# A change to a kernel

A Trainium2 kernel in raw Bass. Each change is traced through the code before it is run; then its result is given, and at the end why.

## The inputs

From the reference program:

~~~python
kernel_name = 'mk_cond_seq_d1_seqx_r4_0b3fc7'
_drawn_inputs = setup_inputs
def setup_inputs(seed: int=0):
    np.random.seed(seed)
    _w = jnp.asarray
    def _rec_inputs():
        import jax
        import jax.numpy as jnp
        _rk = jax.random.key(seed)
        x = -0.0003929 + 0.9999 * jax.random.normal(jax.random.fold_in(_rk, 1), (128, 64, 256), jnp.float32)
        _lenS = 64 - jax.random.randint(jax.random.fold_in(_rk, 7), (128,), 0, max(1, 64 // 4) + 1, jnp.int32)
        _lenS2 = 64 - jax.random.randint(jax.random.fold_in(_rk, 8), (128,), 0, max(1, 64 // 4) + 1, jnp.int32)
        cond_256 = -0.0209273 + 1.04763 * jax.random.normal(jax.random.fold_in(_rk, 11), (128, 64), jnp.float32)
        return (x, cond_256)
    x, cond_256 = _rec_inputs()
    def _L0_cond_setup():
        import jax, jax.numpy as jnp
        import numpy as np
        EPS = 1e-06
        def act_quant(x):
            scale = 127.0 / jnp.clip(jnp.max(jnp.abs(x), axis=-1, keepdims=True), 1e-05, None)
            return jnp.clip(jnp.round(x * scale), -128.0, 127.0) / scale
        def weight_quant(w):
            scale = 1.0 / jnp.clip(jnp.mean(jnp.abs(w)), 1e-05, None)
            return jnp.clip(jnp.round(w * scale), -1.0, 1.0) / scale
        key = jax.random.key(seed)
        k0, k1, k2, k3, k4 = jax.random.split(key, 5)
        B, S, D, FF, C = (4, 1024, 256, 1024, 64)
        return {'x': jax.random.normal(k0, (B, S, D), jnp.float32), 'cond': jax.random.normal(k1, (B, C), jnp.float32), 'norm_w': jax.random.normal(k2, (D, C), jnp.float32) * 0.02, 'up_w': jax.random.normal(k3, (2 * FF, D), jnp.float32) * 0.02, 'down_w': jax.random.normal(k4, (D, FF), jnp.float32) * 0.02}
    _L0_cond_all = _L0_cond_setup()
    _L0_cond_in = {k: v for k, v in _L0_cond_all.items() if k in ('norm_w', 'up_w', 'down_w')}
    del _L0_cond_all
    return {'x': x, 'cond_256': cond_256, 'L0_cond_norm_w': _L0_cond_in['norm_w'], 'L0_cond_up_w': _L0_cond_in['up_w'], 'L0_cond_down_w': _L0_cond_in['down_w']}
def setup_inputs(seed=0):
    import zlib
    import numpy as np
    out = dict(_drawn_inputs(seed))
    spreads = {}
    factors = {'cond_256': 8.0, 'L0_cond_norm_w': 8.0}
    for name, (base, spread) in spreads.items():
        noise = np.random.default_rng([zlib.crc32(name.encode()), seed]).standard_normal(out[name].shape)
        drawn = base * np.exp(spread * noise) if base else spread * noise
        out[name] = jnp.asarray(drawn.astype(out[name].dtype))
    for name, factor in factors.items():
        out[name] = (out[name] * factor).astype(out[name].dtype)
    return out
~~~

## The kernel

This version passes the check below. Parts that the changes do not touch are left out, as marked.

~~~python
import concourse.bass as bass
from concourse import mybir
from contextlib import ExitStack
def cond_bitlinear_ffn(nc: bass.Bass, x, cond_norm, up_wT, down_wT, out):
    fp32, fp16, bf16 = mybir.dt.float32, mybir.dt.float16, mybir.dt.bfloat16
    int16, int32 = mybir.dt.int16, mybir.dt.int32
    ALU, ACT, AX = mybir.AluOpType, mybir.ActivationFunctionType, mybir.AxisListType
    P = 128
    B, S, D = x.shape
    C = cond_norm.shape[0]
    FF = down_wT.shape[0]
    KD = D // P
    NF = FF // P
    NG = 4
    TOK = NG * P
    NT = B * S // TOK
    G = NT * NG
    BT = TOK // S
    SP_B = P // BT
    CW = 512
    NJ = FF // CW
    VAL, GATE = 0, 1
    AHEAD = 2
    F32G = 2
    XS, HS, QS, US, HA = 6, 3, 6, 3, 4
    DEQ, YS, LATE = 16, 4, 5
    W0, W1 = 8, 60
    NP = (W1 - W0) // 2
    NB = KD * 2
    EPS = 1e-6
    QMIN = 1e-5
    TINY = 1e-30
    TOP, H_ROOM = 2.0 ** 10, 2.0 ** -2
    EXP_BITS = 0x7F800000
    x_tiles = x.rearrange("b s d -> (b s) d").rearrange("(t p n) d -> t p (n d)", p=P, n=NG)
    out_tiles = out.rearrange("b s d -> (b s) d").rearrange("(t p n) d -> t p (n d)", p=P, n=NG)
    def quantised(g):
        return max(0, min(G, g - (2 if g < 20 else 1 if g < W1 + 2 else 0)))
    def downed(g):
        behind = 5 if g < 10 else 4 if g < 24 else 3 if g < G else 0
        return max(0, min(G, g - behind))
    def paired(g):
        return W0 <= g < W1
    def hcount(g):
        return g + 1 - F32G if g < W0 else W0 - F32G + g - W1 + 1
    def hgroup(i):
        return i + F32G if i < W0 - F32G else W1 + i - (W0 - F32G)
    def last_unit(place):
        return NJ * W0 - 1 - (NJ * W0 - 1 - place) % US
    def vals(g, j):
        if g < W0:
            return NJ * g + j + 1
        if g < W1:
            return NJ * W0 + g - W0 + 1
        return NJ * W0 + W1 - W0 + NJ * (g - W1) + j + 1
    def hs(g, j):
        if g < W0:
            return NJ * g + j + 1
        if g < W1:
            return NJ * W0 + 3 * ((g - W0) // 2) + (3 if j else 1 + (g - W0) % 2)
        return NJ * W0 + 3 * NP + NJ * (g - W1) + j + 1
    scale_dram = nc.dram_tensor("scale_dram", [B, D], fp32).ap()
    ctx = ExitStack()
    with ctx:
        def sb(name, shape, dt):
            return ctx.enter_context(nc.sbuf_tensor(name, shape, dt))
        def pb(name, shape, dt=fp32):
            return ctx.enter_context(nc.psum_tensor(name, shape, dt))
        def sem(name):
            return ctx.enter_context(nc.semaphore(name))
        ident = sb("ident", [P, P], fp32)
        ident_bf = sb("ident_bf", [P, P], bf16)
        ones = sb("ones", [P, P], fp32)
        half_neg = sb("half_neg", [P, NG], fp32)
        eps = sb("eps", [P, NG], fp32)
        table = sb("table", [P, 1], fp32)
        cn_sb = sb("cn_sb", [C, B + D], fp32)
        cond_sb, norm_sb = cn_sb[:, 0:B], cn_sb[:, B:B + D]
        scaleT = sb("scaleT", [P, KD, BT], fp32)
        hT32 = sb("hT32", [P, F32G, KD, P], fp32)
        cond_rep = sb("cond_rep", [C, BT, SP_B], fp32)
        scale_nat = sb("scale_nat", [P, D], fp32)
        scale_tok = sb("scale_tok", [P, 2, D], fp32)
        maxima = sb("maxima", [P, 1 + 2 * NJ], fp32)
        chunk_max = sb("chunk_max", [P, 2], fp32)
        top = sb("top", [4, NJ], fp32)
        top_low = sb("top_low", [4, NJ], fp32)
        top_pow = sb("top_pow", [4, NJ], fp32)
        top_diag = sb("top_diag", [4, NJ, 4], fp32)
        power = sb("power", [P, 1 + 2 * NJ], fp32)
        recip = sb("recip", [P, 1 + 2 * NJ], fp32)
        comp = sb("comp", [P, NJ, 2], fp32)
        w_in = sb("w_in", [P, NJ, 2, KD, CW], fp32)
        w_hi = sb("w_hi", [P, NJ, 2, KD, CW], fp16)
        w_lo = sb("w_lo", [P, NJ, 2, KD, CW], fp16)
        wt_raw = w_in[:, 0, :, :, :].rearrange("p s k c -> p (s k) c")
        wt_full = w_in[:, 1, :, :, :].rearrange("p s k c -> p (s k) c")
        dw = sb("dw", [P, NF, D], fp32)
        dw_abs = sb("dw_abs", [P, NF, D], bf16)
        dw_int = sb("dw_int", [P, NF, D], int16)
        dw_q = sb("dw_q", [P, NF, D], bf16)
        dsum = sb("dsum", [P, 1], fp32)
        dmean = sb("dmean", [P, 1], fp32)
        drec = sb("drec", [P, 1], fp32)
        dmean127 = sb("dmean127", [P, 1], fp32)
        x_sb = sb("x_sb", [P, XS, NG, D], fp32)
        squares_out = sb("squares_out", [P, 2, NG, D], bf16)
        msq = sb("msq", [P, 2, NG], fp32)
        msq_eps = sb("msq_eps", [P, 2, NG], fp32)
        rms = sb("rms", [P, 2, NG], fp32)
        rms_s = sb("rms_s", [P, 2, NG], fp32)
        h = sb("h", [P, 2, D], fp32)
        h_hl = sb("h_hl", [P, 2, 2, D], fp16)
        hp = sb("hp", [P, 2, 2, NB, P], fp32)
        hp_hl = sb("hp_hl", [P, 2, 2, 2, NB, P], fp16)
        hpT = sb("hpT", [P, 2, 2, 2, NB, P], fp16)
        wt_hi = sb("wt_hi", [P, 4, CW], fp16)
        wt_lo = sb("wt_lo", [P, 4, CW], fp16)
        u_two = sb("u_two", [P, CW], fp32)
        u_three = sb("u_three", [P, CW], fp32)
        val_one = sb("val_one", [P, CW], fp32)
        val_two = sb("val_two", [P, CW], fp32)
        hT = sb("hT", [P, HS, 2, KD, P], fp16)
        gel = sb("gel", [P, US + 1, CW], fp32)
        act_h = sb("act_h", [P, HA, NJ, CW], fp32)
        tmax = sb("tmax", [P, 2], fp32)
        tmax_last = sb("tmax_last", [P, 4], fp32)
        tclip = sb("tclip", [P, 2], fp32)
        trec = sb("trec", [P, 2], fp32)
        trec127 = sb("trec127", [P, 2], fp32)
        deq = sb("deq", [P, DEQ], fp32)
        q_int = sb("q_int", [P, 2, FF], int16)
        q_bf = sb("q_bf", [P, 2, FF], bf16)
        qT = sb("qT", [P, QS, NF, P], bf16)
        y_sc = sb("y_sc", [P, YS, D], fp32)
        y_out = sb("y_out", [P, 2, NG, D], fp32)
        ps_gate = [pb(f"ps_gate{i}", [P, CW]) for i in range(US)]
        ps_val = [pb(f"ps_val{i}", [P, CW]) for i in range(US)]
        ps_y = [pb(f"ps_y{i}", [P, CW]) for i in range(2)]
        ps_chainU, ps_one, ps_two = ps_gate[2], ps_gate[1], ps_val[2]
        ps_awake, ps_scaleT, ps_rep = ps_gate[2], ps_val[2], ps_val[2]
        ps_xT, ps_nat, ps_chain = ps_y[0], ps_y[1], ps_y[1]
        cond_loaded = sem("cond_loaded")
        w_loaded = [[sem(f"w_loaded{j}{s}") for s in range(2)] for j in range(NJ)]
        dw_loaded = sem("dw_loaded")
        x_first = [sem(f"x_first{i}") for i in range(F32G)]
        x_loaded = [sem(f"x_loaded{i}") for i in range(XS)]
        scale_stored = sem("scale_stored")
        scale_loaded = [sem(f"scale_loaded{i}") for i in range(2)]
        hT_loaded = [sem(f"hT_loaded{i}") for i in range(HS)]
# ... lines 151 to 223 left out
        def _(sp):
            def load_w(j, s):
                sp.dma_start(w_in[:, j, s, :, :], up_wT[:, j, s, :, :]).then_inc(w_loaded[j][s], 16)
            def load_x(t):
                if t >= XS:
                    sp.wait_ge(y_summed, NG * (t - XS + 1))
                sp.dma_start(x_sb[:, t % XS, :, :].rearrange("p n d -> p (n d)"), x_tiles[t, :, :])\
                    .then_inc(x_loaded[t % XS], 16)
            def load_scale(t):
                if t == 1:
                    sp.wait_ge(scale_stored, 16)
                if t >= 2:
                    last = NG * (t - 1) - 1
                    if paired(last):
                        sp.wait_ge(pair_mul, last - W0 + 1)
                    else:
                        sp.wait_ge(hmul_ready, hcount(last))
                rows = scale_dram[BT * t:BT * (t + 1), :].unsqueeze(1).broadcast_to([BT, SP_B, D])
                sp.dma_start(scale_tok[:, t % 2, :], rows).then_inc(scale_loaded[t % 2], 16)
            def turn_h(g):
                i = hcount(g) - 1
                sp.wait_ge(lo_ready, hcount(g))
                if i >= HS:
                    sp.wait_ge(val_ready, vals(hgroup(i - HS), NJ - 1))
                sp.dma_start_transpose(out=hT[:, i % HS, :, :, :].rearrange("p s k t -> p (s k) t"),
                                       in_=h_hl[:, g % 2, :, :].rearrange("p s d -> p (s d)"))\
                    .then_inc(hT_loaded[i % HS], 16)
            def turn_pair(i, part):
                sp.wait_ge(pair_lo, 2 * i + part + 1)
                if i >= 2:
                    sp.wait_ge(two_ready, 2 * (i - 1))
                sp.dma_start_transpose(out=hpT[:, i % 2, part, :, :, :].rearrange("p s b t -> p (s b) t"),
                                       in_=hp_hl[:, i % 2, part, :, :, :].rearrange("p s b t -> p (s b t)"))\
                    .then_inc((own_loaded, sums_loaded)[part][i % 2], 16)
            def turn_q(g):
                sp.wait_ge(q_ready, g + 1)
                if g >= QS:
                    sp.wait_ge(y_ready, g - QS + 1)
                sp.dma_start_transpose(out=qT[:, g % QS, :, :], in_=q_bf[:, g % 2, :])\
                    .then_inc(qT_loaded[g % QS], 16)
            def store(t):
                sp.wait_ge(y_summed, NG * (t + 1))
                sp.dma_start(out_tiles[t, :, :], y_out[:, t % 2, :, :].rearrange("p n d -> p (n d)"))\
                    .then_inc(y_stored[t % 2], 16)
# ... lines 268 to 282 left out
            def loads(g):
                t, n = g // NG, g % NG
                if n == (0 if paired(g) else 2) and t + 2 < NT:
                    load_scale(t + 2)
                if g in (4, 6, 9):
                    load_x({4: 3, 6: 4, 9: 5}[g])
                done, before = downed(g - 2) // NG, downed(g - 3) // NG
                for i in range(before, min(done, NT - 1)):
                    store(i)
                    if i + XS < NT:
                        load_x(i + XS)
            def turn_quantised(g):
                for i in range(quantised(g - 1), min(quantised(g), G - 1)):
                    turn_q(i)
            for g in range(F32G, W0):
                if g + AHEAD < W0:
                    turn_h(g + AHEAD)
                elif g + 1 == W0:
                    turn_pair(0, 0)
                    turn_pair(0, 1)
# ... lines 303 to 314 left out
                loads(g)
                turn_quantised(g)
                loads(g + 1)
            turn_quantised(W1 - 1)
            for g in range(W1, G + 2):
                if g + AHEAD < G:
                    turn_h(g + AHEAD)
                turn_quantised(g)
                loads(g)
            for n in range(NG):
                if n < NG - 1:
                    sp.wait_ge(y_summed, NG * (NT - 1) + n + 1)
                else:
                    sp.wait_ge(last_y, 1)
                sp.dma_start(out_tiles[NT - 1, :, n * D:(n + 1) * D], y_out[:, (NT - 1) % 2, n, :])\
                    .then_inc(y_stored[(NT - 1) % 2], 16)
            sp.wait_ge(y_stored[0], 16 * (NT // 2))
            sp.wait_ge(y_stored[1], 16 * (NT // 2 - 1 + NG))
        @block.gpsimd
        def _(pool):
            def rms_of(t, lo=0, hi=NG):
                i = t + 1 if t or lo else 0
                pool.wait_ge(msq_ready, i + 1)
                nc.gpsimd.tensor_tensor(msq_eps[:, t % 2, lo:hi], msq[:, t % 2, lo:hi], eps[:, lo:hi], ALU.add)\
                    .then_inc(rms_step, 1)
                pool.wait_ge(rms_step, i + 1)
                if t >= 2:
                    pool.wait_ge(rms_s_ready, t - 1)
                if t == 2:
                    pool.wait_ge(h_ready, NJ * F32G)
                nc.gpsimd.tensor_tensor(rms[:, t % 2, lo:hi], msq_eps[:, t % 2, lo:hi], half_neg[:, lo:hi], ALU.pow)\
                    .then_inc(rms_ready, 1)
            def low_part(g):
                pool.wait_ge(hi_ready, hcount(g))
                nc.gpsimd.tensor_tensor(h_hl[:, g % 2, 1, :], h[:, g % 2, :], h_hl[:, g % 2, 0, :], ALU.subtract)\
                    .then_inc(lo_ready, 1)
            def pair_sums(i):
                pool.wait_ge(pair_mul, 2 * i + 2)
                if i >= 2:
                    pool.wait_ge(pair_lo, 2 * (i - 1))
                own, sums = hp[:, i % 2, 0, :, :], hp[:, i % 2, 1, :, :]
                nc.gpsimd.tensor_tensor(sums[:, 0, :], own[:, 2, :], own[:, 3, :], ALU.add).then_inc(pair_sum, 1)
                nc.gpsimd.tensor_tensor(sums[:, 2, :], own[:, 0, :], own[:, 2, :], ALU.subtract).then_inc(pair_sum, 1)
                pool.wait_ge(pair_sum, 4 * i + 1)
                nc.gpsimd.tensor_tensor(sums[:, 1, :], sums[:, 0, :], own[:, 0, :], ALU.subtract).then_inc(pair_sum, 1)
                pool.wait_ge(pair_sum, 4 * i + 3)
                nc.gpsimd.tensor_tensor(sums[:, 3, :], own[:, 1, :], sums[:, 1, :], ALU.subtract).then_inc(pair_sum, 1)
            def pair_low(i, part):
                pool.wait_ge(pair_hi, 2 * i + part + 1)
                nc.gpsimd.tensor_tensor(hp_hl[:, i % 2, part, 1, :, :], hp[:, i % 2, part, :, :],
                                        hp_hl[:, i % 2, part, 0, :, :], ALU.subtract).then_inc(pair_lo, 1)
            def pair_second(i):
                g = W0 + 2 * i + 1
                pool.wait_ge(val_added, 2 * i + 1)
                pool.wait_ge(gelu_ready, NJ * (g + 1))
                pool.wait_ge(qint_ready, g - HA + 1)
                nc.gpsimd.tensor_tensor(act_h[:, g % HA, 1, :], val_two[:, :], gel[:, US, :], ALU.mult)\
                    .then_inc(pair_h, 1)
            def weight_sum(n):
                if n == 0:
                    pool.wait_ge(wlo_ready, 2)
                    pool.wait_ge(whi_ready, 2)
                    pool.wait_ge(val_ready, NJ * F32G)
                    pool.wait_ge(w_loaded[1][GATE], 16)
                    pool.wait_ge(w_loaded[1][VAL], 16)
                if n % 2 == 1:
                    pool.wait_ge(wt_sum, n)
                left, right = ((w_in[:, 1, VAL, 0, :], w_in[:, 1, GATE, 0, :]), (w_in[:, 1, VAL, 1, :], wt_raw[:, 0, :]),
                               (w_in[:, 1, VAL, 1, :], w_in[:, 1, VAL, 0, :]), (w_in[:, 1, GATE, 1, :], wt_raw[:, 1, :]))[n]
                nc.gpsimd.tensor_tensor(wt_raw[:, n, :], left, right, ALU.subtract).then_inc(wt_sum, 1)
            def weight_sum_low(n):
                pool.wait_ge(wt_scaled, n + 1)
                nc.gpsimd.tensor_tensor(wt_lo[:, n, :], wt_full[:, n, :], wt_hi[:, n, :], ALU.subtract).then_inc(wt_ready, 1)
            def sum_y(g):
                t, n = g // NG, g % NG
                if n == 0 and t >= 2:
                    pool.wait_ge(y_stored[t % 2], 16 * (t // 2))
                if g >= G - LATE:
                    pool.wait_ge(q_ready, G)
                pool.wait_ge(y_scaled, g + 1)
                nc.gpsimd.tensor_tensor(y_out[:, t % 2, n, :], y_sc[:, g % YS, :], x_sb[:, t % XS, n, :], ALU.add)\
                    .then_inc(y_summed, 1)
            nc.gpsimd.memset(half_neg[:, :], -0.5).then_inc(const_ready, 1)
            nc.gpsimd.memset(eps[:, :], EPS).then_inc(const_ready, 1)
            nc.gpsimd.memset(ident[:, :], 0.0).then_inc(const_ready, 1)
            nc.gpsimd.memset(ones[:, :], 1.0).then_inc(const_ready, 1)
            pool.wait_ge(const_ready, 4)
            nc.gpsimd.affine_select(out=ident[:, :], in_=ident[:, :], compare_op=ALU.not_equal, fill=1.0,
                                    base=0, pattern=[[-1, P]], channel_multiplier=1).then_inc(const_ready, 1)
            nc.gpsimd.memset(tmax_last[:, :], QMIN).then_inc(identb_ready, 1)
            pool.wait_ge(const_ready, 5)
            nc.gpsimd.tensor_copy(ident_bf[:, :], ident[:, :]).then_inc(identb_ready, 1)
            rms_of(0, 0, F32G)
            rms_of(0, F32G, NG)
            low_part(2)
            low_part(3)
            rms_of(1)
            def sum_downed(g):
                for i in range(downed(g - 2), min(downed(g - 1), G - 1)):
                    sum_y(i)
            def next_rms(g):
                if g % NG == 1 and g // NG + 1 < NT:
                    rms_of(g // NG + 1)
            for g in range(F32G, W0):
                if g + AHEAD < W0:
                    low_part(g + AHEAD)
                else:
                    pair_sums(g + AHEAD - W0)
                    pair_low(g + AHEAD - W0, 0)
                    pair_low(g + AHEAD - W0, 1)
                sum_downed(g)
                next_rms(g)
                if g < 6:
                    weight_sum(g - 2)
                if g == 5:
                    weight_sum_low(0)
                if g >= 6:
                    weight_sum_low(g - 5)
            weight_sum_low(3)
            rms_of(W0 // NG + 1)
            for i in range(NP):
                g = W0 + 2 * i
                if i >= 1:
                    pair_second(i - 1)
                sum_downed(g)
                if i + 2 < NP:
                    pair_sums(i + 2)
                    pair_low(i + 2, 0)
                    pair_low(i + 2, 1)
                elif i + 2 == NP:
                    low_part(W1)
                    low_part(W1 + 1)
                if g % NG == 2 and g // NG + 2 < NT:
                    rms_of(g // NG + 2)
                sum_downed(g + 1)
            pair_second(NP - 1)
            for g in range(W1, G + 2):
                if g + AHEAD < G:
                    low_part(g + AHEAD)
                sum_downed(g)
        @block.scalar
        def _(act):
            def square(t, n):
                if t == 0 and n < F32G:
                    act.wait_ge(x_first[n], 16)
                elif n == 0 or (t == 0 and n == F32G):
                    act.wait_ge(x_loaded[t % XS], 16 * (t // XS + 1))
                if n == 0 and t >= 2:
                    act.wait_ge(rms_ready, t)
                return nc.scalar.activation(squares_out[:, t % 2, n, :], x_sb[:, t % XS, n, :], ACT.Square,
                                            scale=D ** -0.5, accum_out=msq[:, t % 2, n:n + 1])
            def high_part(g):
                i = hcount(g) - 1
                act.wait_ge(hmul_ready, hcount(g))
                if i >= 2:
                    act.wait_ge(hT_loaded[(i - 2) % HS], 16 * ((i - 2) // HS + 1))
                nc.scalar.copy(h_hl[:, g % 2, 0, :], h[:, g % 2, :]).then_inc(hi_ready, 1)
            def w_high(j):
                act.wait_ge(recip_ready, 1 + j)
                for s in (GATE, VAL):
                    col = 1 + 2 * j + (s if j == 0 else 0)
                    nc.scalar.activation(w_hi[:, j, s, :, :], w_in[:, j, s, :, :], ACT.Copy,
                                         scale=recip[:, col:col + 1]).then_inc(whi_ready, 1)
            def gelu(u):
                g, j = u // NJ, u % NJ
                if g < F32G:
                    act.wait_ge(rms_ready, 1)
                    scale = rms[:, 0, g:g + 1]
                else:
                    scale = comp[:, j, GATE:GATE + 1]
                if g == F32G:
                    act.wait_ge(comp_ready, j + 1)
                if u >= NJ * W1:
                    before = ((W1 - 2, 0), (W1 - 1, 0), (W1 - 2, 1))[u % US] if u < NJ * W1 + US else divmod(u - US, NJ)
                    act.wait_ge(h_ready, hs(*before))
                elif u >= US:
                    act.wait_ge(h_ready, u - US + 1)
                act.wait_ge(gate_ready, u + 1)
                nc.scalar.activation(gel[:, u % US, :], ps_gate[u % US][:, :], ACT.Gelu, scale=scale)\
                    .then_inc(gelu_ready, 1)
            def pair_high(i, part):
                if part == 0:
                    act.wait_ge(pair_mul, 2 * i + 2)
                else:
                    act.wait_ge(pair_sum, 4 * i + 4)
                if i >= 2:
                    act.wait_ge((own_loaded, sums_loaded)[part][i % 2], 16 * (i // 2))
                nc.scalar.copy(hp_hl[:, i % 2, part, 0, :, :], hp[:, i % 2, part, :, :]).then_inc(pair_hi, 1)
            def pair_copy(i, n):
                act.wait_ge(u_ready, 3 * i + n + 1)
                if n == 0:
                    act.wait_ge(gelu_ready, NJ * W0 + 4 * i - (2 if i else 0))
                    nc.scalar.copy(ps_one[:, :], ps_chainU[:, :]).then_inc(u_copied, 1)
                else:
                    if i >= 1:
                        act.wait_ge(val_added, 2 * i if n == 1 else 2 * i - 1)
                    nc.scalar.activation((u_two, u_three)[n - 1][:, :], ps_chainU[:, :], ACT.Copy, scale=comp[:, 1, VAL:VAL + 1])\
                        .then_inc(u_copied, 1)
            def pair_gelu(i, n):
                u, g = NJ * W0 + 4 * i + n, W0 + 2 * i + n // 2
                place = (0, 2, 1, US)[n]
                if n == 3:
                    if i >= 1:
                        act.wait_ge(pair_h, i)
                elif i >= 1:
                    act.wait_ge(h_ready, hs(g - 2, n % 2))
                else:
                    act.wait_ge(h_ready, last_unit(place) + 1)
                act.wait_ge(gate_ready, u + 1)
                bank = (ps_gate[0], ps_one, ps_gate[0], ps_chainU)[n]
                nc.scalar.activation(gel[:, place, :], bank[:, :], ACT.Gelu, scale=comp[:, n % 2, GATE:GATE + 1])\
                    .then_inc(gelu_ready, 1)
            def pair_quantise(g):
                act.wait_ge(trec127_ready, g - W0 + 4)
                act.wait_ge(q_ready, g - 1)
                nc.scalar.activation(q_int[:, g % 2, :], act_h[:, g % HA, :, :].rearrange("p j c -> p (j c)"), ACT.Copy,
                                     scale=trec127[:, g % 2:g % 2 + 1]).then_inc(qint_ready, 1)
            def weight_sum_high(n):
                act.wait_ge(wt_sum, n + 1)
                nc.scalar.activation(wt_hi[:, n, :], wt_raw[:, n, :], ACT.Copy, scale=recip[:, 3:4]).then_inc(wt_hi_ready, 1)
            def weight_sum_full(n):
                if n == 0:
                    act.wait_ge(wt_sum, 4)
                    act.wait_ge(wlo_ready, 4)
                    act.wait_ge(whi_ready, 4)
                nc.scalar.activation(wt_full[:, n, :], wt_raw[:, n, :], ACT.Copy, scale=recip[:, 3:4]).then_inc(wt_scaled, 1)
            def last_take():
                act.wait_ge(last_turned[0], 1)
                nc.scalar.copy(qT[:, (G - 1) % QS, 0:NF // NJ, :].rearrange("p f t -> p (f t)"),
                               ps_gate[2][:, :].bitcast(bf16)[:, 0:CW]).then_inc(last_qT[0], 1)
            def scale_y(g):
                if g >= YS:
                    act.wait_ge(y_summed, g - YS + 1)
                act.wait_ge(deq_ready, g + 1)
                act.wait_ge(y_ready, g + 1)
                nc.scalar.activation(y_sc[:, g % YS, :], ps_y[g % 2][:, 0:D], ACT.Copy,
                                     scale=deq[:, g % DEQ:g % DEQ + 1]).then_inc(y_scaled, 1)
            for n in range(F32G):
                nc.scalar.dma_start(x_sb[:, 0, n, :], x_tiles[0, :, n * D:(n + 1) * D]).then_inc(x_first[n], 16)
            act.wait_ge(const_ready, 1)
            nc.scalar.activation(table[:, :], half_neg[:, 0:1], ACT.Gelu).then_inc(table_ready, 1)
            square(0, 0)
            square(0, 1).then_inc(msq_ready, 1)
            square(0, 2)
            square(0, 3).then_inc(msq_ready, 1)
            gelu(0)
            gelu(1)
            w_high(0)
            high_part(2)
            square(1, 0)
            square(1, 1)
            gelu(2)
            high_part(3)
            square(1, 2)
            square(1, 3).then_inc(msq_ready, 1)
            w_high(1)
            def scale_downed(g):
                for i in range(downed(g - 2), min(downed(g - 1), G - 1)):
                    if i == G - 2:
                        last_take()
                    scale_y(i)
            def squares(t, n):
                if 2 <= t < NT:
                    square(t, n)
                    ins = square(t, n + 1)
                    if n == 2:
                        ins.then_inc(msq_ready, 1)
            for g in range(F32G, W0):
                gelu(NJ * g - 1)
                if g + AHEAD < W0:
                    high_part(g + AHEAD)
                else:
                    pair_high(g + AHEAD - W0, 0)
                scale_downed(g)
                if g == 3:
                    act.wait_ge(dw_loaded, 16)
                    nc.scalar.activation(dw_abs[:, :, :], dw[:, :, :], ACT.Abs, accum_out=dsum[:, :])\
                        .then_inc(dsum_ready, 1)
                if g == 5:
                    act.wait_ge(drec_ready, 1)
                    nc.scalar.activation(dw_int[:, :, :], dw[:, :, :], ACT.Copy, scale=drec[:, 0:1])\
                        .then_inc(dwint_ready, 1)
                if 3 <= g < 7:
                    weight_sum_high(g - 3)
                if g >= 6:
                    weight_sum_full(2 * (g - 6))
                    weight_sum_full(2 * (g - 6) + 1)
                if g % NG < 2:
                    squares(g // NG + 1, 2 * (g % NG))
                elif g + 2 >= W0:
                    squares(W0 // NG + 1, 2 * (g + 2 - W0))
                    pair_high(g + 2 - W0, 1)
                gelu(NJ * g)
            gelu(NJ * W0 - 1)
            for i in range(NP):
                g = W0 + 2 * i
                pair_copy(i, 0)
                scale_downed(g)
                pair_gelu(i, 0)
                pair_copy(i, 1)
                for n in range(quantised(g - 1), quantised(g)):
                    pair_quantise(n)
                pair_gelu(i, 1)
                pair_copy(i, 2)
                squares(g // NG + 2, g % NG)
                if i + 2 < NP:
                    pair_high(i + 2, 0)
                elif i + 2 == NP:
                    high_part(W1)
                pair_gelu(i, 2)
                pair_gelu(i, 3)
                if i + 2 < NP:
                    pair_high(i + 2, 1)
                elif i + 2 == NP:
                    high_part(W1 + 1)
                scale_downed(g + 1)
                for n in range(quantised(g), quantised(g + 1)):
                    pair_quantise(n)
            for g in range(W1, G + 2):
                if W1 < g <= G:
                    gelu(NJ * g - 1)
                if g + AHEAD < G:
                    high_part(g + AHEAD)
                scale_downed(g)
                if g < G:
                    gelu(NJ * g)
        @block.vector
        def _(dve):
            count = [0]
            def chain(ins):
                count[0] += 1
                ins.then_inc(setup_step, 1)
                dve.wait_ge(setup_step, count[0])
            def power_of_two(i, lo, hi):
                n = hi - lo
                dve.wait_ge(row_ready, i + 1)
                chain(nc.vector.tensor_reduce(top[0:n, i:i + 1], ps_chain[0:n, 0:P], AX.X, ALU.max))
                chain(nc.vector.tensor_scalar(top_low[0:n, i:i + 1], top[0:n, i:i + 1], TINY, 1.0 / TOP, ALU.max, ALU.mult))
                chain(nc.vector.tensor_scalar(top_pow[0:n, i:i + 1].bitcast(int32), top_low[0:n, i:i + 1].bitcast(int32),
                                              EXP_BITS, None, ALU.bitwise_and))
                nc.vector.tensor_scalar(top_diag[0:n, i, 0:n], ident[0:n, 0:n], top_pow[0:n, i:i + 1], None, ALU.mult)\
                    .then_inc(top_ready, 1)
            def take_power(i, lo, hi):
                dve.wait_ge(spread_ready, i + 1)
                nc.vector.reciprocal(recip[:, lo:hi], ps_chain[:, P:P + hi - lo]).then_inc(recip_ready, 1)
                chain(nc.vector.tensor_copy(power[:, lo:hi], ps_chain[:, P:P + hi - lo]))
            def weight_comp(j):
                lo = 1 + 2 * j
                both = power[:, lo:lo + 2] if j == 0 else power[:, lo:lo + 1].broadcast_to([P, 2])
                nc.vector.tensor_scalar(comp[:, j, :], both, power[:, 0:1], 1.0 / H_ROOM, ALU.mult, ALU.mult)\
                    .then_inc(comp_ready, 1)
            def first_scale():
                dve.wait_ge(scaleT_summed, 1)
                nc.vector.tensor_scalar(scaleT[:, :, :].rearrange("p k b -> p (k b)"), ps_scaleT[:, 0:KD * BT], 1.0, None,
                                        ALU.add).then_inc(scaleT_ready, 1)
                dve.wait_ge(scaleT_ready, 1)
            def take_xT(g):
                dve.wait_ge(xT_turned, g + 1)
                nc.vector.tensor_tensor(hT32[:, g, :, :].rearrange("p k (b s) -> p (k b) s", s=SP_B),
                                        ps_xT[:, 0:D].rearrange("p (c s) -> p c s", s=SP_B),
                                        scaleT[:, :, :].rearrange("p k b -> p (k b)").unsqueeze(2)
                                        .broadcast_to([P, KD * BT, SP_B]), ALU.mult).then_inc(hT32_ready, 1)
            def scale_max():
                dve.wait_ge(nat_summed, 1)
                nc.vector.tensor_scalar(scale_nat[:, :], ps_nat[:, 0:D], 1.0, None, ALU.add).then_inc(scale_ready, 1)
                dve.wait_ge(scale_ready, 1)
                nc.vector.tensor_reduce(maxima[:, 0:1], scale_nat[:, :], AX.X, ALU.max, apply_absolute_value=True)\
                    .then_inc(wmax_ready, 1)
            def scale_first_tile():
                dve.wait_ge(rep_summed, 1)
                nc.vector.tensor_scalar(scale_tok[:, 0, :], ps_rep[:, 0:D], 1.0, None, ALU.add)\
                    .then_inc(scale0_ready, 1)
            def weight_max(j, s):
                col = 1 + 2 * j + s
                dve.wait_ge(w_loaded[j][s], 16)
                if j == 0:
                    nc.vector.tensor_reduce(maxima[:, col:col + 1], w_in[:, j, s, :, :], AX.XY, ALU.max,
                                            apply_absolute_value=True).then_inc(wmax_ready, 1)
                    return
                nc.vector.tensor_reduce(chunk_max[:, s:s + 1], w_in[:, j, s, :, :], AX.XY, ALU.max,
                                        apply_absolute_value=True).then_inc(chunk_ready, 1)
                if s == VAL:
                    dve.wait_ge(chunk_ready, 2)
                    nc.vector.tensor_tensor(maxima[:, 3:4], chunk_max[:, 0:1], chunk_max[:, 1:2], ALU.max)\
                        .then_inc(wmax_ready, 1)
            def weight_low(j, s):
                col = 1 + 2 * j + (s if j == 0 else 0)
                dve.wait_ge(whi_ready, 2 * j + (1 if s == GATE else 2))
                nc.vector.scalar_tensor_tensor(w_lo[:, j, s, :, :], w_in[:, j, s, :, :], recip[:, col:col + 1],
                                               w_hi[:, j, s, :, :], ALU.mult, ALU.subtract).then_inc(wlo_ready, 1)
            def scale_rms(t):
                dve.wait_ge(rms_ready, t + 2)
                nc.vector.tensor_scalar(rms_s[:, t % 2, :], rms[:, t % 2, :], recip[:, 0:1], H_ROOM, ALU.mult, ALU.mult)\
                    .then_inc(rms_s_ready, 1)
            def scale_h(g):
                t, n = g // NG, g % NG
                if n == 0:
                    scale_rms(t)
                if n == 0 or g == F32G:
                    dve.wait_ge(rms_s_ready, t + 1)
                    dve.wait_ge(x_loaded[t % XS], 16 * (t // XS + 1))
                    if t == 0:
                        dve.wait_ge(scale0_ready, 1)
                    else:
                        dve.wait_ge(scale_loaded[t % 2], 16 * ((t + 1) // 2 if t % 2 else t // 2))
                if paired(g):
                    i, m = divmod(g - W0, 2)
                    if i >= 2:
                        dve.wait_ge(pair_lo, 2 * (i - 1))
                    nc.vector.scalar_tensor_tensor(hp[:, i % 2, 0, KD * m:KD * (m + 1), :].rearrange("p k c -> p (k c)"),
                                                   x_sb[:, t % XS, n, :], rms_s[:, t % 2, n:n + 1], scale_tok[:, t % 2, :],
                                                   ALU.mult, ALU.mult).then_inc(pair_mul, 1)
                    return
                if hcount(g) > 2:
                    dve.wait_ge(lo_ready, hcount(g) - 2)
# ... lines 730 to 744 left out
            def pair_first_chunk(i, m):
                g = W0 + 2 * i + m
                dve.wait_ge(gelu_ready, NJ * g + 1)
                dve.wait_ge(val_ready, vals(g, 0))
                nc.vector.scalar_tensor_tensor(act_h[:, g % HA, 0, :], ps_val[m][:, :], comp[:, 0, VAL:VAL + 1],
                                               gel[:, m, :], ALU.mult, ALU.mult).then_inc(h_ready, 1)
            def pair_add(i, m):
                dve.wait_ge(two_ready, 2 * i + 2 - m)
                dve.wait_ge(u_copied, 3 * i + 2 + m)
                if i >= 1:
                    if m == 1:
                        dve.wait_ge(pair_h, i)
                    else:
                        dve.wait_ge(h_ready, hs(W0 + 2 * i - 2, 1))
                nc.vector.scalar_tensor_tensor((val_one, val_two)[m][:, :], ps_two[:, :], comp[:, 1, VAL:VAL + 1],
                                               (u_two, u_three)[m][:, :], ALU.mult, ALU.add).then_inc(val_added, 1)
            def pair_first(i):
                g = W0 + 2 * i
                pair_add(i, 0)
                dve.wait_ge(val_added, 2 * i + 2)
                dve.wait_ge(gelu_ready, NJ * (g + 1))
                nc.vector.tensor_tensor(act_h[:, g % HA, 1, :], val_one[:, :], gel[:, 2, :], ALU.mult).then_inc(h_ready, 1)
            def token_scale(g):
# ... lines 768 to 771 left out
                else:
                    dve.wait_ge(h_ready, hs(g, 1))
                nc.vector.tensor_reduce(tmax[:, i:i + 1], act_h[:, g % HA, :, :], AX.XY, ALU.max,
                                        apply_absolute_value=True).then_inc(tmax_ready, 1)
                dve.wait_ge(tmax_ready, g + 1)
                nc.vector.tensor_scalar(tclip[:, i:i + 1], tmax[:, i:i + 1], QMIN, None, ALU.max)\
                    .then_inc(tclip_ready, 1)
                dve.wait_ge(tclip_ready, g + 1)
                nc.vector.reciprocal(trec[:, i:i + 1], tclip[:, i:i + 1]).then_inc(trec_ready, 1)
            def dequant_scale(g):
                if g >= DEQ:
                    dve.wait_ge(y_scaled, g - DEQ + 1)
                nc.vector.tensor_scalar(deq[:, g % DEQ:g % DEQ + 1], tclip[:, g % 2:g % 2 + 1], dmean127[:, 0:1], None,
                                        ALU.mult).then_inc(deq_ready, 1)
            def quantise(g, there=False):
                i = g % 2
                if there:
                    dve.wait_ge(qint_ready, g + 1)
                    dve.wait_ge(qT_loaded[(g - 2) % QS], 16 * ((g - 2) // QS + 1))
                    nc.vector.tensor_copy(q_bf[:, i, :], q_int[:, i, :]).then_inc(q_ready, 1)
                    return
                dve.wait_ge(trec_ready, g + 1)
                nc.vector.tensor_scalar(q_int[:, i, :], act_h[:, g % HA, :, :].rearrange("p j c -> p (j c)"),
# ... lines 795 to 799 left out
            def last_part(lo, hi, i):
                u = NJ * G - 1
                dve.wait_ge(gelu_ready, u + 1)
                dve.wait_ge(last_half, i + 1)
                nc.vector.scalar_tensor_tensor(act_h[:, (G - 1) % HA, NJ - 1, lo:hi], ps_val[(u + i) % US][:, 0:hi - lo],
                                               comp[:, NJ - 1, VAL:VAL + 1], gel[:, u % US, lo:hi], ALU.mult, ALU.mult)\
                    .then_inc(last_h, 1)
                dve.wait_ge(last_h, i + 1)
                nc.vector.tensor_reduce(tmax_last[:, 1 + i:2 + i], act_h[:, (G - 1) % HA, NJ - 1, lo:hi], AX.X, ALU.max,
                                        apply_absolute_value=True).then_inc(last_max, 1)
            def last_group():
                g, i = G - 1, (G - 1) % 2
                dve.wait_ge(identb_ready, 1)
                dve.wait_ge(h_ready, hs(G - 1, 0))
                nc.vector.tensor_reduce(tmax_last[:, 0:1], act_h[:, g % HA, 0, :], AX.X, ALU.max,
                                        apply_absolute_value=True).then_inc(last_max, 1)
                last_part(0, CW // 2, 0)
                last_part(CW // 2, CW, 1)
                dve.wait_ge(last_max, 3)
                nc.vector.tensor_reduce(tclip[:, i:i + 1], tmax_last[:, :], AX.X, ALU.max).then_inc(tclip_ready, 1)
                dve.wait_ge(tclip_ready, g + 1)
                nc.vector.reciprocal(trec[:, i:i + 1], tclip[:, i:i + 1]).then_inc(trec_ready, 1)
# ... lines 822 to 831 left out
            def down_weight_mean():
                dve.wait_ge(dtotal_ready, 1)
                chain(nc.vector.tensor_scalar(dmean[:, :], ps_y[1][:, 0:1], 1.0 / (D * FF), QMIN, ALU.mult, ALU.max))
                nc.vector.reciprocal(drec[:, :], dmean[:, :]).then_inc(drec_ready, 1)
                chain(nc.vector.tensor_scalar(dmean127[:, :], dmean[:, :], 1.0 / 127.0, None, ALU.mult))
            def ternary_down_weights():
                dve.wait_ge(dwint_ready, 1)
                nc.vector.tensor_scalar(dw_q[:, :, :], dw_int[:, :, :], 1.0, -1.0, ALU.min, ALU.max)\
                    .then_inc(dw_ready, 1)
            dve.wait_ge(cond_loaded, 16)
# ... lines 842 to 871 left out
            def quantise_step(g):
                for i in range(quantised(g - 1), quantised(g)):
                    token_scale(i)
                    if g >= 4:
                        dequant_scale(i)
                    quantise(i)
            def scale_step(g):
                for n in range(quantised(g - 1), quantised(g)):
                    token_scale(n)
                    dequant_scale(n)
                    dve.wait_ge(trec_ready, n + 1)
                    dve.wait_ge(qint_ready, n - 1)
                    nc.vector.tensor_scalar(trec127[:, n % 2:n % 2 + 1], trec[:, n % 2:n % 2 + 1], 127.0, None, ALU.mult)\
                        .then_inc(trec127_ready, 1)
            for g in range(F32G, W0):
                if g + AHEAD < W0:
                    scale_h(g + AHEAD)
                else:
                    scale_h(2 * (g + AHEAD) - W0)
                    scale_h(2 * (g + AHEAD) - W0 + 1)
                combine(NJ * g - 1)
                if g == 4:
# ... lines 894 to 900 left out
            for i in range(NP):
# ... lines 902 to 910 left out
                if i + 2 < NP:
                    scale_h(g + 4)
                    scale_h(g + 5)
                elif i + 2 == NP:
                    scale_h(W1)
                    scale_h(W1 + 1)
# ... lines 917 to 922 left out
            for g in range(W1, G):
                if g + AHEAD < G:
                    scale_h(g + AHEAD)
                if g > W1:
                    combine(NJ * g - 1)
# ... lines 928 to 931 left out
        def _(pe):
            def keep_awake(n):
                for _ in range(n):
                    nc.tensor.transpose(ps_awake[:, 0:P], ident[:, :], ident[:, :])
            def first_scale():
                for k in range(KD):
                    ins = nc.tensor.matmul(ps_scaleT[:, k * BT:(k + 1) * BT], norm_sb[:, k * P:(k + 1) * P],
                                           cond_sb[:, 0:BT], start=True, stop=True)
                ins.then_inc(scaleT_summed, 1)
            def turn_x(g):
                pe.wait_ge(x_first[g], 16)
                if g >= 1:
                    pe.wait_ge(hT32_ready, g)
                for k in range(KD):
                    ins = nc.tensor.transpose(ps_xT[:, k * P:(k + 1) * P], x_sb[:, 0, g, k * P:(k + 1) * P], ident[:, :])
                ins.then_inc(xT_turned, 1)
            def rows(i, lo, hi, ready):
                pe.wait_ge(wmax_ready, ready)
                if i >= 1:
                    pe.wait_ge(recip_ready, i)
                nc.tensor.transpose(ps_chain[0:hi - lo, 0:P], maxima[:, lo:hi], ident[:, :]).then_inc(row_ready, 1)
            def spread(i, lo, hi):
                pe.wait_ge(top_ready, i + 1)
                n = hi - lo
                nc.tensor.matmul(ps_chain[:, P:P + n], ones[0:n, :], top_diag[0:n, i, 0:n], start=True, stop=True)\
                    .then_inc(spread_ready, 1)
            def project_f32(bank, g, j, s):
                for k in range(KD):
                    ins = nc.tensor.matmul(bank[:, :], hT32[:, g, k, :], w_in[:, j, s, k, :], start=(k == 0),
                                           stop=(k == KD - 1))
                return ins
            def project(bank, g, j, s):
                if paired(g):
# ... lines 965 to 973 left out
                for k in range(KD):
                    ins = nc.tensor.matmul(bank[:, :], parts[:, 1, k, :], w_hi[:, j, s, k, :], start=False,
                                           stop=(k == KD - 1))
                return ins
            def product(bank, i, part, b, hi, lo, start):
                left = hpT[:, i % 2, part, :, b, :]
                nc.tensor.matmul(bank[:, :], left[:, 0, :], hi, start=start, stop=False, skip_group_check=not start)
                nc.tensor.matmul(bank[:, :], left[:, 0, :], lo, start=False, stop=False, skip_group_check=not start)
                return nc.tensor.matmul(bank[:, :], left[:, 1, :], hi, start=False, stop=True, skip_group_check=not start)
            def own_weight(s, k):
                return w_hi[:, 1, s, k, :], w_lo[:, 1, s, k, :]
            def sum_weight(n):
                return wt_hi[:, n, :], wt_lo[:, n, :]
            def pair(i):
                g = W0 + 2 * i
# ... lines 989 to 1017 left out
            def half(u, s):
                g, j = u // NJ, u % NJ
                if NJ * W1 <= u < NJ * W1 + US:
                    if s == GATE:
                        pe.wait_ge(gelu_ready, NJ * W1)
                    elif u % US < 2:
                        pe.wait_ge(h_ready, hs(W1 - 2 + u % US, 0))
                    else:
                        pe.wait_ge(val_added, 2 * NP)
                elif u >= US:
                    if s == GATE:
                        pe.wait_ge(gelu_ready, u - US + 1)
# ... lines 1030 to 1047 left out
            def last_val():
                g, j, u = G - 1, NJ - 1, NJ * G - 1
                left = hT[:, (hcount(g) - 1) % HS, :, :, :]
                for i in range(2):
                    lo, hi = i * CW // 2, (i + 1) * CW // 2
                    pe.wait_ge(h_ready, hs(*divmod(u - US + i, NJ)))
                    bank = ps_val[(u + i) % US]
                    parts = [(left[:, p, k, :], w, k) for p, w in ((0, w_hi), (0, w_lo), (1, w_hi)) for k in range(KD)]
                    for m, (part, w, k) in enumerate(parts):
                        ins = nc.tensor.matmul(bank[:, 0:CW // 2], part, w[:, j, VAL, k, lo:hi], start=(m == 0),
                                               stop=(m == len(parts) - 1))
                    ins.then_inc(last_half, 1)
            def last_turn():
                pe.wait_ge(identb_ready, 2)
                pe.wait_ge(gelu_ready, NJ * G)
                pe.wait_ge(q_ready, G)
                for j in range(NJ):
                    bank = (ps_gate[2], ps_gate[0])[j][:, :].bitcast(bf16)
                    for f in range(NF // NJ):
                        c = j * CW + f * P
                        ins = nc.tensor.transpose(bank[:, f * P:(f + 1) * P], q_bf[:, (G - 1) % 2, c:c + P], ident_bf[:, :])
                    ins.then_inc(last_turned[j], 1)
            def last_down():
                g = G - 1
                pe.wait_ge(y_scaled, g - 1)
                for f in range(NF):
                    if f % (NF // NJ) == 0:
                        pe.wait_ge(last_qT[f // (NF // NJ)], 1)
                    ins = nc.tensor.matmul(ps_y[g % 2][:, 0:D], qT[:, g % QS, f, :], dw_q[:, f, :], start=(f == 0),
                                           stop=(f == NF - 1))
                ins.then_inc(y_ready, 1)
            def down(g):
                if g == 0:
                    pe.wait_ge(dw_ready, 1)
                if g >= 2:
                    pe.wait_ge(y_scaled, g - 1)
                pe.wait_ge(qT_loaded[g % QS], 16 * (g // QS + 1))
                for f in range(NF):
                    ins = nc.tensor.matmul(ps_y[g % 2][:, 0:D], qT[:, g % QS, f, :], dw_q[:, f, :], start=(f == 0),
                                           stop=(f == NF - 1))
                ins.then_inc(y_ready, 1)
# ... lines 1089 to 1113 left out
            def downs(g):
                for i in range(downed(g - 1), min(downed(g), G - 1)):
                    if i == G - 2:
                        last_turn()
                    down(i)
            def step(g):
                for u in range(NJ * g, NJ * (g + 1)):
                    half(u, GATE)
                    if u < NJ * G - 1:
                        half(u, VAL)
                    else:
                        last_val()
# ... lines 1126 to 1139 left out
def chunks_first(up_w):
    ff, k = 512, 128
    w = up_w.reshape(2, up_w.shape[0] // (2 * ff), ff, up_w.shape[1] // k, k)
    return w.transpose(4, 1, 0, 3, 2).copy()
def kernel(x, cond_256, L0_cond_norm_w, L0_cond_up_w, L0_cond_down_w):
    import numpy as _np
# ... lines 1146 to 1155 left out
    args = [nc.dram_tensor(name, a.shape, _mybir.dt.from_np(a.dtype), kind="ExternalInput").ap()
            for name, a in laid_out.items()]
    out = nc.dram_tensor("out", laid_out["x"].shape, _mybir.dt.float32, kind="ExternalOutput").ap()
    cond_bitlinear_ffn(nc, *args, out)
    r = _run(nc, [laid_out], core_ids=[0])
    return r.results[0]["out"]
~~~

## The check

Each version is built for the chip and then run in the instruction-level simulator with its race detector on. The run must end, and the outputs must be finite and agree with the reference within bounds. A version can fail by a data race, a semaphore race, a deadlock, NaN or inf, wrong values, a read of memory that it has not written, or a refusal by the build. The simulator fills memory that was never written with NaN and refuses most reads of bytes that still belong to an earlier tile.

## Change 1, to the kernel above

~~~diff
--- before.py
+++ after.py
@@ -35,9 +35,9 @@
     x_tiles = x.rearrange("b s d -> (b s) d").rearrange("(t p n) d -> t p (n d)", p=P, n=NG)
     out_tiles = out.rearrange("b s d -> (b s) d").rearrange("(t p n) d -> t p (n d)", p=P, n=NG)
     def quantised(g):
-        return max(0, min(G, g - (2 if g < 20 else 1 if g < W1 + 2 else 0)))
+        return max(0, min(G, g - (2 if g < 20 else 1 if g < W1 else 0)))
     def downed(g):
-        behind = 5 if g < 10 else 4 if g < 24 else 3 if g < G else 0
+        behind = 5 if g < 10 else 4 if g < W1 else 3 if g < G else 0
         return max(0, min(G, g - behind))
     def paired(g):
         return W0 <= g < W1
@@ -426,9 +426,7 @@
                 next_rms(g)
                 if g < 6:
                     weight_sum(g - 2)
-                if g == 5:
-                    weight_sum_low(0)
-                if g >= 6:
+                if g >= 5:
                     weight_sum_low(g - 5)
             weight_sum_low(3)
             rms_of(W0 // NG + 1)
@@ -583,8 +581,8 @@
                 gelu(NJ * g - 1)
                 if g + AHEAD < W0:
                     high_part(g + AHEAD)
-                else:
-                    pair_high(g + AHEAD - W0, 0)
+                elif g + 1 == W0:
+                    pair_high(0, 1)
                 scale_downed(g)
                 if g == 3:
                     act.wait_ge(dw_loaded, 16)
@@ -594,21 +592,29 @@
                     act.wait_ge(drec_ready, 1)
                     nc.scalar.activation(dw_int[:, :, :], dw[:, :, :], ACT.Copy, scale=drec[:, 0:1])\
                         .then_inc(dwint_ready, 1)
-                if 3 <= g < 7:
+                if 3 <= g < 6:
                     weight_sum_high(g - 3)
-                if g >= 6:
-                    weight_sum_full(2 * (g - 6))
-                    weight_sum_full(2 * (g - 6) + 1)
+                if g == 5:
+                    weight_sum_high(3)
+                    weight_sum_full(0)
+                if g == 6:
+                    weight_sum_full(1)
+                    weight_sum_full(2)
+                if g == 7:
+                    weight_sum_full(3)
                 if g % NG < 2:
                     squares(g // NG + 1, 2 * (g % NG))
                 elif g + 2 >= W0:
                     squares(W0 // NG + 1, 2 * (g + 2 - W0))
-                    pair_high(g + 2 - W0, 1)
                 gelu(NJ * g)
+                if g + 2 >= W0:
+                    pair_high(g + 2 - W0, 0)
             gelu(NJ * W0 - 1)
             for i in range(NP):
                 g = W0 + 2 * i
                 pair_copy(i, 0)
+                if i == 0:
+                    pair_high(1, 1)
                 scale_downed(g)
                 pair_gelu(i, 0)
                 pair_copy(i, 1)
~~~

### Trace

1. The diff, hunk by hunk.
 - `quantised`: the lag of 1 ends at `g < W1` instead of `g < W1 + 2`. This touches the indices of turn_q and of the vector-side `quantise_step`.
 - `downed`: the lag of 4 lasts to W1 instead of 24. This touches the order of down, `scale_y`, `sum_y`, store and `load_x`.
 - Pool: `weight_sum_low(g - 5)` for `g >= 5` (wt_lo, `wt_scaled`, `wt_ready`).
 - Scalar setup loop, first half: `pair_high(0, 1)` at g = 7 replaces `pair_high(g + AHEAD - W0, 0)`.
 - Scalar setup loop, second half: `weight_sum_high` and `weight_sum_full` are spread anew over g = 3..7 (wt_hi, wt_full, `wt_sum`, `wt_hi_ready`, `wt_scaled`). `pair_high(g + 2 - W0, 0)` moves behind `gelu(NJ * g)`, and `pair_high(1, 1)` moves into the pair loop (hp_hl, `pair_hi`).

2. `quantised`. The sizes are B*S = 8192, TOK = 512, NT = 16, G = 64. Old values at 59..62 are 58, 59, 60, 62; new values are 58, 60, 61, 62. Groups 58 and 59 therefore both fall in step 60. Can group 59 be complete there? Its second chunk is `pair_second(NP - 1)` on Pool, which waits `val_added` 51, `gelu_ready` 120 and `qint_ready` 56. All three come from the pair loops, before step 60. For turn_q(59), `sp.wait_ge(y_ready, g - QS + 1)` asks for 54, and down(53) belongs to `downed(58)` = 54. No cycle shows. The tails of token_scale and quantise and lines 928 to 931 are left out, so the vector side of step 60 is not fully visible.

3. `downed`. At 23, 24, 59, 60 the new values are 19, 20, 55, 57. Does the later y starve x_sb? Tile t needs `y_summed` at 4(t-5). Pool reaches that at its `sum_downed` for g = 4t-15, SP loads at g = 4t-14, and `squares(t, 0)` comes at g = 4t-8. Six groups of slack remain. y_out: `sum_y(56)` waits `y_stored[0]` at 112, which is tiles 0, 2, ..., 12, and tile 12 is stored long before step 61. `sum_y(59)`, with its wait on `q_ready` 64, still falls in `sum_downed(64)`, as `downed` is unchanged from 60 on. This hunk closes.

4. Pool's `weight_sum_low`. Old: g = 5 gives 0, g = 6 gives 1, g = 7 gives 2. New: the same three. The hunk changes the text only.

5. `pair_high` order. New sequence: g = 6 tail (0,0); g = 7 head (0,1); g = 7 tail (1,0); pair loop i = 0, (1,1). `pair_low` waits `pair_hi` at 2i + part + 1, so counts 1, 2, 3, 4 name the right parts. Could pair 0 need part (1,1)? `pair_copy(0, 0)` stands before `pair_high(1, 1)` and waits `u_ready` 1. The products use hpT of pair 0, whose high parts (0,0) and (0,1) are already issued. Most of pair is left out, so this rests on the printed indices.

6. Pool stands at `pair_low(0, 1)` in its g = 6 until the scalar engine reaches its g = 7 head. In between, the scalar engine runs `weight_sum_full(1)` and `(2)`, which have no wait for n > 0, then `gelu(12)`, `pair_high(0, 0)` and `gelu(13)`. None of their printed waits names a later Pool instruction at that point. `pair_high(0, 1)` waits `pair_sum` 4, which `pair_sums(0)` gives before `pair_low`. This closes too.

7. The weight sums. New scalar trips: g = 3 gives high(0); g = 4 gives high(1); g = 5 gives high(2), high(3), full(0). In the old code high(3) and full(0) stood at g = 6. `weight_sum_high(3)` has `act.wait_ge(wt_sum, n + 1)`, that is 4, and `weight_sum_full(0)` also has `act.wait_ge(wt_sum, 4)`. Who gives the fourth increment? `weight_sum(n)` on Pool ends in `.then_inc(wt_sum, 1)`, called as `weight_sum(g - 2)` for g < 6: g = 2, 3, 4, 5 give n = 0, 1, 2, 3. The fourth increment therefore belongs to Pool's g = 5 trip.

8. What precedes it in that trip? Pool's order at g = 5 is `low_part(7)`, `sum_downed(5)`, `next_rms(5)`, `weight_sum(3)`. `low_part(7)` needs `hi_ready` for group 7, and `high_part(7)` stands at the head of the scalar g = 5, so it passes. `sum_downed(5)` covers `downed(3)` = 0 to `downed(4)` = 0, so it is empty. `next_rms(5)`: `g % NG == 1` holds and 5 // 4 + 1 = 2 < 16, so `rms_of(2)` runs. With t = 2, i = 3, and its first line is `pool.wait_ge(msq_ready, i + 1)`, that is 4.

9. Where does `msq_ready` reach 4? The scalar prologue gives `square(0, 1)` = 1, `square(0, 3)` = 2, `square(1, 3)` = 3. In the loop, g = 2 and g = 3 have g % 4 of 2 and 3 with g + 2 < 8, so there are no squares. g = 4 calls `squares(2, 0)`, where `if n == 2:` is false, so no increment. g = 5 calls `squares(2, 2)`, which attaches the increment to `square(2, 3)`: the fourth.

10. Does `squares(2, 2)` come before the new waits on the scalar queue? In the g = 5 body the lines stand in this order: `weight_sum_high(g - 3)`, then the new `if g == 5:` with `weight_sum_high(3)` and `weight_sum_full(0)`, then `if g % NG < 2: squares(...)`. The squares stand behind the wait on `wt_sum` 4. The Trainium skill describes the ScalarE and GpSimd queues as strict FIFO, and each sequencer works through its own stream, so neither engine can step past its wait.

11. The cycle: the scalar engine at g = 5 waits `wt_sum` 4 with the value at 3. Pool at g = 5 waits `msq_ready` 4 with the value at 3. Each increment stands behind the other's wait. Could another engine supply either? The printed increments of `wt_sum` are only in `weight_sum` and those of `msq_ready` only on scalar squares. The left-out lines in these loops are on SP, vector and PE, which do not run those two functions.

12. Why was the old order free? At g = 5 the scalar engine waited only for `wt_sum` 3, given in Pool's g = 4. It then ran `squares(2, 2)`, freeing `rms_of(2)` and `weight_sum(3)`, and asked for `wt_sum` 4 at g = 6. The constants agree with that reading.

13. Earlier failures? Up to this point the scalar and Pool streams match the old ones, and `quantised` and `downed` agree with the old values for g < 24. Nothing earlier is altered. The cycle depends on no timing: it holds on every schedule and comes early, in the setup loop. The forecast is a deadlock between the scalar engine and GpSimd at g = 5, over `wt_sum` 4 and `msq_ready` 4.

Verdict before the run: it deadlocks (chance of passing: 2 in 100).

### Result

The version deadlocked.

~~~text
DeadlockException: Deadlock detected!
simulate(): machine quiescent with 31 timeline(s) still parked — deadlock:
  core 0 I-1299: parked on SemWait { wait: SyncWait { sync_type: semaphore, id: 136, ant_name: Some("wt_sum"), wait_mode: sem_ge_imm, wait_value: Some(4), wait_reg: None }, receive_overhead_ns: 8 }
  core 0 I-2706: parked on SemWait { wait: SyncWait { sync_type: semaphore, id: 187, ant_name: Some("gelu_ready"), wait_mode: sem_ge_imm, wait_value: Some(11), wait_reg: None }, receive_overhead_ns: 11 }
  core 0 I-4439: parked on SemWait { wait: SyncWait { sync_type: semaphore, id: 187, ant_name: Some("gelu_ready"), wait_mode: sem_ge_imm, wait_value: Some(11), wait_reg: None }, receive_overhead_ns: 29 }
  core 0 I-565: parked on SemWait { wait: SyncWait { sync_type: semaphore, id: 184, ant_n
~~~

## Trying a fix

Step 11 found this cycle: I-1299's `wt_sum` 4 is ScalarE's wait. The two `gelu_ready` 11 lines wait for `gelu(10)`, queued behind it; the message is cut after that. `squares(2, 2)` must precede `weight_sum_high(3)` and `weight_sum_full(0)`, which can stay at g = 5.

~~~diff
--- before.py
+++ after.py
@@ -595,7 +595,4 @@
                 if 3 <= g < 6:
                     weight_sum_high(g - 3)
-                if g == 5:
-                    weight_sum_high(3)
-                    weight_sum_full(0)
                 if g == 6:
                     weight_sum_full(1)
@@ -607,4 +604,7 @@
                 elif g + 2 >= W0:
                     squares(W0 // NG + 1, 2 * (g + 2 - W0))
+                if g == 5:
+                    weight_sum_high(3)
+                    weight_sum_full(0)
                 gelu(NJ * g)
                 if g + 2 >= W0:
~~~

The fourth `msq_ready` now precedes the wait on `wt_sum` 4, so `rms_of(2)` and `weight_sum(3)` can run. No count changes. The risk is a hidden second cycle: Pool's `weight_sum_low(2)` stands behind `pair_low(1, 1)`, which needs `pair_high(1, 1)`, now behind `pair_copy(0, 0)` and `u_ready` 1. If the left-out part of `pair` waits for `wt_ready` before that increment, it deadlocks again. A pass is more likely than not. Chance of passing: 66 in 100.

The patched version passed the check.

The run confirms that the cycle is gone in the simulator; the patched version was not run on a chip. The printed part of the message names `wt_sum` but not `msq_ready`, so Pool's half of the cycle is read from the code. The patch cures the fault and gives up only the place of two calls ahead of `squares(2, 2)`. The cause's "must precede" holds only while Pool runs `next_rms(g)` ahead of `weight_sum(g - 2)`. The forecast's second cycle was a guess at left-out lines of `pair`, and did not show. The other hunks were not tested alone.

## Why change 1 failed

The rule comes from the code: two in-order streams cannot proceed when each waits for an increment standing behind the other's wait. Before the change, `squares(2, 2)` at g = 5 preceded the scalar wait for the fourth sum at g = 6, which protected these lines. A chip (not run) would hang too: the cycle is independent of timing, and the Trainium skill's page on debugging hangs lists unsatisfiable semaphore waits as a cause.

The trace in hindsight. Step 10 decided it, with steps 7 to 9 supplying the counts. Step 2 is wrong in a detail: the left-out lines 768 to 771 are the head of `token_scale`, and its tail is printed. Step 6's list of scalar work leaves out `squares(3, 0)` at g = 6; its wait on `rms_ready` 3 is met by `rms_of(1)` ahead of Pool's loop, so the step's conclusion stands. Steps 2 and 5 leaned on left-out lines of `token_scale`, `quantise` and `pair`. The patched version keeps the changes to `quantised`, `downed` and the `pair_high` order, so in the simulator the doubts of steps 2 and 5 close and the conclusions of steps 3 and 6 hold; on a chip they are not run.

To carry over. When a wait is moved earlier on one engine's stream, list the increments that now stand behind it, and check that the engine supplying the awaited count does not first wait, itself or through another engine, for one of them, here on a different semaphore in the same loop trip.
